# A change to a kernel

A Trainium2 kernel in raw Bass. Each change is traced through the code before it is run; then its result is given, and at the end why.

## The inputs

From the reference program:

~~~python
kernel_name = 'mk_conv_preact_d2_conv_nhwc64_r2_83c83b'
~~~

The reference program's inputs, by name, type and shape:

~~~text
x: float32 [32, 64, 32, 32]
L0_conv_qkv_w: float32 [64, 192]
L0_conv_qkv_b: float32 [192]
L0_conv_proj_w: float32 [64, 64]
L0_conv_proj_b: float32 [64]
L0_conv_meta_w1: float32 [2, 128]
L0_conv_meta_b1: float32 [128]
L0_conv_meta_w2: float32 [128, 4]
L0_conv_meta_b2: float32 [4]
L0_conv_tau: float32 [4]
L0_conv_ln1_g: float32 [64]
L0_conv_ln1_b: float32 [64]
L0_conv_ln2_g: float32 [64]
L0_conv_ln2_b: float32 [64]
L0_conv_ffn_w1: float32 [64, 256]
L0_conv_ffn_b1: float32 [256]
L0_conv_ffn_w2: float32 [256, 64]
L0_conv_ffn_b2: float32 [64]
L1_conv_conv_w: float32 [16, 64]
L1_conv_W1: float32 [448, 448]
L1_conv_b1: float32 [448]
L1_conv_W2: float32 [448, 448]
L1_conv_b2: float32 [448]
L1_conv_out_w: float32 [64, 7]
~~~

## The kernel

This version passes the check below. Parts that the changes do not touch are left out, as marked.

~~~python
from contextlib import ExitStack
import numpy as np
import concourse.bass as bass
from concourse import mybir
F32 = mybir.dt.float32
U32 = mybir.dt.uint32
ALU = mybir.AluOpType
ACT = mybir.ActivationFunctionType
X = mybir.AxisListType.X
B, C, H, W = 32, 64, 32, 32
PAIRS = B // 2
PIX = H * W
WS, SHIFT, HEADS = 8, 4, 4
DH = C // HEADS
TOK = WS * WS
UNITS = 2 * PAIRS
COLS = 512
WIN = 8
# ... lines 19 to 24 stand in the diff
EXP_LN = "natural_log_exp_and_others"
BLOCKS = 16
TOP = 6
OC = C // 10 + 1
INDIM = TOP * C + TOK
MT = INDIM // 4
OUTDIM = TOK * OC
def after(eng, sem, count, limit=None):
    if isinstance(count, int):
        if limit is not None:
            count = min(count, limit)
        if count <= 0:
            return
    eng.wait_ge(sem, count)
def there(index, limit):
    return not isinstance(index, int) or 0 <= index < limit
def build(nc, x, qkv_w, proj_w, meta_w1, meta_b1, meta_w2, meta_b2, tau, ffn_w1, ffn_b1, ffn_w2,
          conv_w, mlp_w1, mlp_b1, mlp_w2, mlp_b2, out_w, c_vecs, c_consts, c_rel, c_mask, c_iota,
          rec_dram, bias_dram, out):
    with ExitStack() as whole:
        def sb(stack, name, shape, dt=F32):
            return stack.enter_context(nc.sbuf_tensor(name, shape, dt))
        def ps(stack, name, shape):
            return stack.enter_context(nc.psum_tensor(name, shape, F32))
        def sem(stack, name):
            return stack.enter_context(nc.semaphore(name))
        xs = sb(whole, "xs", [128, PAIRS, PIX])
        consts = sb(whole, "consts", [128, 3 * 128 + HEADS])
        ident, sum_head, sum_image = (consts[:, 128 * n:128 * (n + 1)] for n in range(3))
        delta = consts[:, 3 * 128:]
        vecs = sb(whole, "vecs", [128, 9])
# ... lines 56 to 75 stand in the diff
                       .then_inc(n["rowsum"], 1)
                if there(p - 1, PAIRS):
                    after(eng, n["square"], p)
                    after(eng, n["var"], p - 2)
# ... lines 80 to 93 stand in the diff
                       .then_inc(n["mean"], 1)
                if there(p - 1, PAIRS):
                    after(eng, n["sqsum"], p)
                    after(eng, n["ln"], p - 2)
                    eng.matmul(var_ps[1 - k][:, 0:W], mean_group[:, :], sqsum[:, 1 - k],
                               start=True, stop=True).then_inc(n["var"], 1)
            def scalar(eng, p, k):
                if there(p, PAIRS):
                    after(eng, n["centred"], p + 1)
                    after(eng, n["sqsum"], p - 1)
                    eng.activation(square[:, k], dst[:, p], ACT.Square).then_inc(n["square"], 1)
                if there(p - 1, PAIRS):
                    after(eng, n["var"], p)
                    after(eng, n["normed"], p - 2)
                    eng.activation(lnvar[:, 1 - k], var_ps[1 - k][:, 0:W], ACT.Ln, bias=eps[:, 0:1])\
                       .then_inc(n["ln"], 1)
                    eng.wait_ge(n["ln"], p)
                    eng.activation(rstd[:, 1 - k], lnvar[:, 1 - k], ACT.Exp, scale=-0.5)\
                       .then_inc(n["rstd"], 1)
            def pool(eng, p, k):
                if there(p, PAIRS):
                    after(eng, n["rstd"], p + 1)
                    after(eng, n["square"], p + 1)
# ... lines 117 to 131 stand in the diff
                step(eng, PAIRS + 1, 1)
            return n, run, vector, tensor, scalar, pool, rstd
        fw1 = sb(whole, "fw1", [128, 2, 2, 128])
        fw2_in, fw2 = (sb(whole, n, [128, 2, C]) for n in ("fw2_in", "fw2"))
        fb1 = sb(whole, "fb1", [128, 2])
        forward_in = sem(whole, "forward_in")
        attention = whole.enter_context(ExitStack())
        eps = sb(whole, "eps", [128, 2])
        wqkv = sb(attention, "wqkv", [128, 3, 128])
        wq, wk, wv = (wqkv[:, n] for n in range(3))
        wp = sb(attention, "wp", [128, 128])
        bp = sb(attention, "bp", [128, 1])
        head_scale = sb(attention, "head_scale", [128, HEADS])
        bias_tab = sb(attention, "bias_tab", [128, 4, 2, HEADS, TOK])
        with ExitStack() as stage:
            consts_in = sem(stage, "consts_in")
            w_in = sem(stage, "w_in")
            zeroed = sem(stage, "zeroed")
            chain = sem(stage, "chain")
            hid_ps_ready = sem(stage, "hid_ps_ready")
            hid_ready = sem(stage, "hid_ready")
            bias_ps_ready = sem(stage, "bias_ps_ready")
            bias_rows_ready = sem(stage, "bias_rows_ready")
            bias_out = sem(stage, "bias_out")
            bias_in = sem(stage, "bias_in")
            bp_mean = sem(stage, "bp_mean")
            x_in = [sem(stage, f"x_in{k}") for k in range(2)]
# ... lines 159 to 178 stand in the diff
                     (mw2[:, :], meta_w2), (mb2[:, :], column(meta_b2))]
            for lo, hi in HALVES:
                loads += [(wqkv[lo:hi, :, lo:hi], qkv_w.rearrange("c (t n) -> c t n", t=3)), (pw[lo:hi, :], proj_w)]
            loads += [(mask[:, :, :, :], c_mask),
                      (tau_sb[:, :], tau.rearrange("(a n) -> a n", a=1).broadcast_to([128, HEADS]))]
            x_pairs = x.rearrange("(a p) c h w -> a c p (h w)", a=2)
# ... lines 185 to 213 stand in the diff
                    def load_pair(i, k):
                        after(sp, x_in[k], 32 * i)
                        for a, (lo, hi) in enumerate(HALVES):
                            sp.dma_start(xs[lo:hi, 2 * i + k], x_pairs[a, :, 2 * i + k]).then_inc(x_in[k], 16)
                    sp.dma_start(consts[:, :], c_consts).then_inc(consts_in, 16)
                    load_pair(0, 0)
                    load_pair(0, 1)
                    with sp.Fori(1, PAIRS // 2) as i:
                        load_pair(i, 0)
                        load_pair(i, 1)
                    sp.wait_ge(bias_rows_ready, CHUNKS)
                    sp.dma_start(bias_dram, bias_rows[:, :, :].rearrange("h n m -> h (n m)")).then_inc(bias_out, 16)
                    sp.wait_ge(bias_out, 16)
                    for lo, hi in HALVES:
                        sp.dma_start(bias_q[lo:hi], bias_dram.rearrange("h (q k) -> q h k", k=TOK)).then_inc(bias_in, 16)
                @block.scalar
                def _(act):
                    act.preload_act_table_set(EXP_LN)
                    act.wait_ge(zeroed, 1)
# ... lines 233 to 239 stand in the diff
                    pool.memset(wp[:, :], 0.0).then_inc(zeroed, 1)
                    gn_run(pool, gn_p)
                @block.vector
                def _(dve):
                    links = [0]
                    def link(ins):
                        links[0] += 1
                        ins.then_inc(chain, 1)
                        dve.wait_ge(chain, links[0])
                    link(dve.memset(eps[:, 0:1], 1e-5))
                    link(dve.memset(eps[:, 1:2], NORM_FLOOR))
# ... lines 251 to 267 stand in the diff
                            last = dve.tensor_tensor(
                                bias_tab[:, kind, w], bias_q[:, :, :],
                                mask[:, kind, w].unsqueeze(1).broadcast_to([128, HEADS, TOK]), ALU.add)
                    link(last)
# ... lines 272 to 279 stand in the diff
                r = 16 * j + WS * wi + SHIFT
                rows = [(r, 0, WS)] if r + WS <= H else [(r, 0, H - r), (0, H - r, WS)]
                for r0, t0, t1 in rows:
                    yield r0, 4, wi, t0, t1, 0, 3, 0, 8
                    yield r0, 28, wi, t0, t1, 3, 4, 0, 4
                    yield r0, 0, wi, t0, t1, 3, 4, 4, 8
        def piece(image, windows, r0, c0, wi, t0, t1, w0, w1, x0, x1):
            img = image.rearrange("c (h w) -> c h w", w=W)[:, r0:r0 + t1 - t0, c0:c0 + (w1 - w0) * (x1 - x0)]
            win = windows.rearrange("c (i j y x) -> c i y j x", i=2, j=4, y=WS)[:, wi, t0:t1, w0:w1, x0:x1]
            return img.rearrange("c h (j x) -> c h j x", x=x1 - x0), win
        forward_loads = [(fw1[lo:hi, a], ffn_w1.rearrange("c (m h) -> c m h", m=2)) for a, (lo, hi) in enumerate(HALVES)]
        forward_loads += [(fw2_in[:, :, :], ffn_w2.rearrange("(m h) c -> h m c", m=2)), (fb1[:, :], ffn_b1)]
        with ExitStack() as stage:
            s = {k: sem(stage, k) for k in (
# ... lines 294 to 318 left out
            zero = sem(stage, "zero")
            forward_zero = sem(stage, "forward_zero")
# ... lines 321 to 331 left out
            def tensor_slot(pe, u, j, q, g):
# ... lines 333 to 364 left out
                if q == 2 and there(u - 2, UNITS):
                    after(pe, s["q_sq_ready"], u + 3, UNITS)
                    after(pe, s["heads_copied"], u - 1)
                    pe.matmul(qn_ps[:, :], wp[:, :], ob[:, :], start=True, stop=True).then_inc(s["proj_ps"], 1)
# ... lines 369 to 410 left out
            def scalar_slot(act, u, j, q, g):
# ... lines 412 to 422 left out
                if q == 0 and there(u - 2, UNITS):
                    after(act, s["mixed"], 4 * u - 4)
                    after(act, s["proj_ps"], u - 2)
                    act.activation(ob[:, :], o_ps[:, :], ACT.Identity, bias=bv).then_inc(s["heads_copied"], 1)
                if q == 0 and there(u + 1, UNITS):
                    after(act, s["q_norm_ps"], u + 2)
                    after(act, s["q_spread"], u + 1)
                    act.activation(rq[:, :], qn_ps[:, :], ACT.Ln, bias=eps[:, 1:2]).then_inc(s["q_ln"], 1)
                    after(act, s["k_norm_ps"], u + 2)
                    after(act, s["k_scaled"], u + 1)
                    act.activation(rk[:, :], kn_ps[:, :], ACT.Ln, bias=eps[:, 1:2]).then_inc(s["k_ln"], 1)
# ... lines 434 to 437 left out
                if q == 1 and there(u + 2, UNITS):
                    after(act, s["q_ps_ready"], u + 3)
                    after(act, s["q_spread"], u + 1)
                    act.activation(q_sb[j][:, :], qn_ps[:, :], ACT.Identity, bias=bq).then_inc(s["q_ready"], 1)
                    after(act, s["q_norm_ps"], u + 2)
                    act.activation(q_sq[:, :], qn_ps[:, :], ACT.Square, bias=bq).then_inc(s["q_sq_ready"], 1)
# ... lines 444 to 446 left out
                    act.activation(k_sb[j][:, :], kn_ps[:, :], ACT.Identity, bias=bk).then_inc(s["k_ready"], 1)
                if q == 2 and there(u - 2, UNITS):
# ... lines 449 to 452 left out
                    act.activation(cc[j][:, :], qn_ps[:, :], ACT.Identity, bias=bp[:, 0:1]).then_inc(s["centred"], 1)
# ... lines 454 to 456 left out
                if q == 3 and there(u - 2, UNITS):
                    after(act, s["var_ps_ready"], u - 1)
                    after(act, s["scaled"], u - 2)
                    act.activation(rs[:, :], vv_ps[:, :], ACT.Ln, bias=eps[:, 0:1]).then_inc(s["var_ln"], 1)
                    act.wait_ge(s["var_ln"], u - 1)
                    act.activation(rs[:, :], rs[:, :], ACT.Exp, scale=-0.5).then_inc(s["rstd_ready"], 1)
                if q == 3 and there(u + 1, UNITS):
                    after(act, s["xw_ready"], u + 3 if j == 1 else u + 2, UNITS)
                    act.activation(xu[:, u + 1], xw[1 - j][:, :], ACT.Identity, bias=b1).then_inc(s["xw_saved"], 1)
            def vector_slot(dve, u, j, q, g):
# ... lines 467 to 478 left out
                if q == 0 and there(u + 2, UNITS):
                    after(dve, s["v_ps_ready"], u + 1)
                    after(dve, s["xw_saved"], u + 1)
                    pair = (u + 2) // 2 if isinstance(u, int) else (u - j) // 2 + 1
# ... lines 483 to 486 left out
                if there(n, DUOS):
                    after(dve, s["exped"], n + 1)
                    after(dve, s["row_recip"], n - 1)
                    dve.tensor_reduce(sm[:, (q - 1) % 2], sc[:, (4 * j + q - 1) % 8].rearrange("c w h k -> c (w h) k"),
                                      X, ALU.add).then_inc(s["row_sum"], 1)
                if q == 3 and there(u - 3, UNITS):
                    after(dve, s["xw_saved"], u - 2)
                    after(dve, s["scaled"], u - 2)
                    dve.scalar_tensor_tensor(xu[:, u - 3], cc[1 - j][:, :], g1, xu[:, u - 3], ALU.mult, ALU.add)\
                       .then_inc(s["normed"], 1)
# ... lines 497 to 506 left out
                if q == 1 and there(u + 1, UNITS):
# ... lines 508 to 510 left out
                    dve.tensor_tensor(k_sb[1 - j][:, :], k_sb[1 - j][:, :], rk[:, :], ALU.mult).then_inc(s["k_scaled"], 1)
# ... lines 512 to 520 left out
                if there(n, DUOS):
                    dve.wait_ge(s["row_sum"], n + 1)
                    after(dve, s["probs"], n - 1)
                    dve.reciprocal(rs8[:, (q - 1) % 2], sm[:, (q - 1) % 2]).then_inc(s["row_recip"], 1)
            def pool_slot(pool, u, j, q, g):
                n = g - 2
                if there(n, DUOS):
                    after(pool, s["row_recip"], n + 1)
                    t = sc[:, (4 * j + q - 2) % 8].rearrange("c w h k -> c (w h) k")
                    pool.tensor_tensor(t, t, rs8[:, q % 2].unsqueeze(2).broadcast_to([128, 2 * HEADS, TOK]),
                                       ALU.mult).then_inc(s["probs"], 1)
# ... lines 532 to 535 left out
                if there(g, DUOS):
                    after(pool, s["row_max"], g + 1)
                    t = sc[:, 4 * j + q].rearrange("c w h k -> c (w h) k")
                    pool.tensor_tensor(t, t, mx[:, q % 2].unsqueeze(2).broadcast_to([128, 2 * HEADS, TOK]),
                                       ALU.subtract).then_inc(s["shifted"], 1)
                if q == 0 and there(u - 3, UNITS):
                    after(pool, s["rstd_ready"], u - 2)
                    pool.tensor_tensor(cc[1 - j][:, :], cc[1 - j][:, :], rs[:, :], ALU.mult).then_inc(s["scaled"], 1)
                if q == 1 and there(u + 2, UNITS):
                    after(pool, s["k_ready"], u + 3)
                    after(pool, s["k_norm_ps"], u + 2)
                    pool.tensor_tensor(k_sq[:, :], k_sb[j][:, :], k_sb[j][:, :], ALU.mult).then_inc(s["k_sq_ready"], 1)
            with nc.Block() as block:
                @block.tensor
                def _(pe):
                    pe.wait_ge(zero, 2)
                    units(pe, tensor_slot)
                @block.scalar
                def _(act):
                    act.preload_act_table_set(EXP_LN)
                    act.wait_ge(zero, 2)
                    units(act, scalar_slot)
                @block.vector
                def _(dve):
                    dve.memset(qd[0][:, :, :, :], 0.0)
                    dve.memset(qd[1][:, :, :, :], 0.0).then_inc(zero, 1)
                    dve.wait_ge(zero, 2)
                    units(dve, vector_slot)
                @block.sync
                def _(sp):
                    sp.wait_ge(forward_zero, 1)
                    for dst, src in forward_loads:
                        sp.dma_start(dst, src).then_inc(forward_in, 16)
                @block.gpsimd
                def _(pool):
                    pool.memset(fw1[:, :, :, :], 0.0).then_inc(forward_zero, 1)
                    pool.memset(vd[0][:, :, :, :], 0.0)
# ... lines 573 to 582 stand in the diff
            fsum = sb(stage, "fsum", [128, 2, 2])
            fb2 = sb(stage, "fb2", [128, 1])
            hs = sb(stage, "hs", [128, 2, 4, COLS])
            cc = sb(stage, "fcc", [128, 4, COLS])
            csq = sb(stage, "fcsq", [128, 2, COLS])
            rs = sb(stage, "frs", [128, 2, COLS])
            upd = sb(stage, "upd", [128, 2, COLS])
            xr = sb(stage, "xr", [128, 2, PIX])
            h_ps = [ps(stage, f"h_ps{m}", [128, COLS]) for m in range(4)]
            c_ps = [ps(stage, f"c_ps{m}", [128, COLS]) for m in range(2)]
            v_ps = [ps(stage, f"v_ps{m}", [128, COLS]) for m in range(2)]
            def steps(eng, step):
# ... lines 595 to 603 left out
            def tensor_step(pe, u, k):
                if there(u, UNITS):
                    for m in range(4):
                        after(pe, s["gelu"], 4 * u - 3 + m)
                        pe.matmul(h_ps[m][:, :], fw1[:, m % 2, m // 2], xu[:, u], start=True, stop=True).then_inc(s["hid_ps"], 1)
                if there(u - 1, UNITS):
                    after(pe, s["centred"], u - 2)
                    if isinstance(u, int) and u == 1:
                        pe.wait_ge(s["chain"], FORWARD_LINKS)
                    for m in range(4):
                        after(pe, s["gelu"], 4 * u - 3 + m)
                        lo, hi = HALVES[m % 2]
                        last = pe.matmul(c_ps[(k - 1) % 2][lo:hi, :], fw2[:, m // 2], hs[:, (k - 1) % 2, m],
                                         start=(m < 2), stop=(m >= 2))
                    last.then_inc(s["out_ps"], 1)
                if there(u - 2, UNITS):
                    after(pe, s["centred"], u - 1)
                    after(pe, s["ln"], u - 3)
                    pe.matmul(v_ps[k % 2][:, :], mean_image, csq[:, k % 2], start=True, stop=True)\
                      .then_inc(s["var_ps"], 1)
            def scalar_step(act, u, k):
                if there(u, UNITS):
                    for m in range(4):
                        after(act, s["hid_ps"], 4 * u + m + 1)
                        after(act, s["out_ps"], u - 1)
                        act.activation(hs[:, k % 2, m], h_ps[m][:, :], ACT.Gelu, bias=fb1[:, m // 2:m // 2 + 1])\
                           .then_inc(s["gelu"], 1)
                if there(u - 1, UNITS):
# ... lines 632 to 635 left out
                    act.activation(csq[:, (k - 1) % 2], c_ps[(k - 1) % 2][:, :], ACT.Square, bias=fb2[:, 0:1])\
                       .then_inc(s["centred"], 1)
                if k % 2 == 1 and there(u - 3, UNITS):
                    act.preload_act_table_set(EXP_LN)
                    for d in (3, 2):
                        after(act, s["var_ps"], u - d + 1)
                        after(act, s["normed"], u - d - 1)
                        act.activation(rs[:, (k - d) % 2], v_ps[(k - d) % 2][:, :], ACT.Ln, bias=eps[:, 0:1])\
                           .then_inc(s["ln"], 1)
                    for d in (3, 2):
                        act.wait_ge(s["ln"], u - d + 1)
                        act.activation(rs[:, (k - d) % 2], rs[:, (k - d) % 2], ACT.Exp, scale=-0.5)\
                           .then_inc(s["rstd"], 1)
            def vector_step(dve, u, k):
                if k % 2 == 1 and there(u - 3, UNITS):
                    for d in (3, 2):
                        after(dve, s["rstd"], u - d + 1)
                        dve.tensor_tensor(cc[:, (k - d) % 4], cc[:, (k - d) % 4], rs[:, (k - d) % 2], ALU.mult)\
                           .then_inc(s["normed"], 1)
                    for d in (3, 2):
                        dve.wait_ge(s["normed"], u - d + 1)
                        after(dve, s["skipped"], u - d - 1)
                        dve.scalar_tensor_tensor(upd[:, (k - d) % 2], cc[:, (k - d) % 4], g2, xu[:, u - d],
                                                 ALU.mult, ALU.add).then_inc(s["update"], 1)
                    pair = (u - 3) // 2 if isinstance(u, int) else (u - k) // 2 + (k - 3) // 2
                    kp = ((k - 3) // 2) % 2
                    for d in (3, 2):
                        j = 3 - d
                        if j == 0:
                            after(dve, s["x_biased"], pair + 1)
                        dve.wait_ge(s["update"], u - d + 1)
                        for pc in gather_pieces(j):
                            img, win = piece(xr[:, kp], upd[:, (k - d) % 2], *pc)
# ... lines 669 to 674 stand in the diff
                    sp.dma_start(xr[lo:hi, k], x_pairs[a, :, p]).then_inc(x_back[k], 16)
            def pool_pair(pool, i, k):
                after(pool, x_back[k], 32 * (i + 1))
                pool.tensor_tensor(xr[:, k], xr[:, k], b2.broadcast_to([128, PIX]), ALU.add).then_inc(s["x_biased"], 1)
            def in_pairs(eng, step, n=PAIRS // 2):
                step(0)
                with eng.Fori(1, n) as i:
                    step(i)
# ... lines 683 to 691 stand in the diff
                    links = [0]
                    def link(ins):
                        links[0] += 1
                        ins.then_inc(s["chain"], 1)
                        dve.wait_ge(s["chain"], links[0])
                    dve.wait_ge(forward_in, 16 * len(forward_loads))
                    link(dve.tensor_reduce(fsum[:, :, 0], fw2_in[:, :, :], X, ALU.add))
                    link(dve.tensor_scalar(fsum[:, :, 1], fsum[:, :, 0], -1.0 / C, None, ALU.mult))
                    link(dve.tensor_tensor(fw2[:, :, :], fw2_in[:, :, :],
                                           fsum[:, :, 1].unsqueeze(2).broadcast_to([128, 2, C]), ALU.add))
                    dve.wait_ge(s["b2_mean"], 1)
                    link(dve.tensor_tensor(fb2[:, :], ffn_bias, c_ps[0][:, 0:1], ALU.subtract))
# ... lines 704 to 711 left out
                def _(act):
                    act.wait_ge(forward_in, 16 * len(forward_loads))
                    act.wait_ge(s["chain"], FORWARD_LINKS)
                    steps(act, scalar_step)
        ys = xs
# ... lines 717 to 719 left out
        tail_in = sem(whole, "tail_in")
        tail_zero = sem(whole, "tail_zero")
        w1 = sb(whole, "w1", [128, TOP // 2, INDIM])
        w1s = sb(whole, "w1s", [128, INDIM])
        w2 = sb(whole, "w2", [MT, 4, OUTDIM])
        mb = sb(whole, "mb", [MT, 4])
        mb2r = sb(whole, "mb2r", [1, OUTDIM])
        one = sb(whole, "one", [1, 128])
        ow = sb(whole, "ow", [128, 128])
        iota = sb(whole, "iota", [128, TOK])
        PICKS = 32
        r = sb(whole, "r", [128, 2, 64, PICKS])
        st_t = sb(whole, "st_t", [128, 2, 256])
        tail_loads = [(iota[:, :], c_iota),
                      (w1[:, :, :], mlp_w1[0:TOP * C].rearrange("(s k) n -> k s n", k=2 * C)),
                      (w2[:, :, :], mlp_w2.rearrange("(m k) n -> k m n", k=MT)), (mb[:, :], mlp_b1),
                      (mb2r[:, :], mlp_b2.rearrange("(a n) -> a n", a=1))]
# ... lines 737 to 749 stand in the diff
                if not there(p, PAIRS):
                    return
                after(pool, n2["rstd"], p + 1)
                after(pool, n2["square"], p + 1)
                after(pool, s["turned"], 4 * (p - 1))
                shape = [128, 4, WS, WS]
                for gy in range(4):
                    last = pool.tensor_tensor(
                        ynow[:, k].rearrange("c (y x h w) -> c y x h w", y=4, x=4, h=WS)[:, gy],
                        ys[:, p].rearrange("c (y h x w) -> c y x h w", y=4, x=4, h=WS)[:, gy],
                        rstd2[:, k].rearrange("c (x w) -> c x w", x=4).unsqueeze(2).broadcast_to(shape), ALU.mult)
                last.then_inc(n2["normed"], 1)
            def tensor_turn(pe, p, k):
# ... lines 763 to 767 left out
                for b in range(4):
                    after(pe, s["turn_copied"], 4 * m - 3 + b)
                    for c in range(2):
                        last = pe.matmul(turn_ps[b][:, c], blocks(k, 2 * b + c), turn[:, 2 * b + c],
                                         start=True, stop=True)
                    last.then_inc(s["turned"], 1)
            def scalar_turn(act, p, k):
                gn_a(act, p, k)
                m = p - 2
                if not there(m, PAIRS):
                    return
                for b in range(4):
                    after(act, s["turned"], 4 * m + 1 + b)
                    act.activation(yt[:, m, 2 * b:2 * b + 2], turn_ps[b][:, :, 0:128], ACT.Copy)
                    act.activation(raw_scores[:, m, 2 * b:2 * b + 2], turn_ps[b][:, :, 128:TURN], ACT.Copy)\
                       .then_inc(s["turn_copied"], 1)
# ... lines 784 to 813 stand in the diff
                    act.preload_act_table_set(EXP_LN)
# ... lines 815 to 821 stand in the diff
                "own", "rows", "exped", "pick", "picked_t", "picked_a", "picked_b", "st_t", "st_copied", "gathered",
                "gathered_copied", "feat_ps", "feat_a", "feat_b", "hid_ps", "hid", "rec_ps", "rec", "mixed",
                "added", "stored")}
            rec_out = [sem(stage, f"rec_out{h}") for h in range(2)]
            rec_in = [sem(stage, f"rec_in{h}") for h in range(2)]
            e = sb(stage, "e", [128, 4, TOK])
            pr, st, cm = (sb(stage, n, [128, 4, TOK]) for n in ("pr", "st", "cm"))
            esum = sb(stage, "esum", [128, 4])
            top = sb(stage, "top", [128, 4, 8])
            tidx = sb(stage, "tidx", [128, 4, 8], U32)
            tidf = sb(stage, "tidf", [128, 4, 8])
            zeros = sb(stage, "zeros", [128, TOK])
            sel = sb(stage, "sel", [128, TOP, 4, TOK])
# ... lines 835 to 841 stand in the diff
            def spread_picks(copy, n, t, half, b):
                lo, hi = HALVES[b]
                return copy(
                    r[lo:hi, t, :, 2 * (TOP * b + 3 * half):2 * (TOP * b + 3 * half + 3)]
                    .rearrange("c p (s a) -> c s p a", a=2),
                    psb[n % 2][lo:hi, 0:384].rearrange("c (s p a) -> c s p a", s=3, a=2))
            def spread_feat(copy, n, a):
                lo, hi = HALVES[a]
                src = psb[6 + n % 2][lo:hi, :].rearrange("c (m x) -> c m x", x=PICKS)[:, :, 0:4 * TOP]
                src = src.rearrange("c m (b s q a) -> c m b s q a", b=2, q=2, a=2)
                for q, (q_lo, q_hi) in enumerate(HALVES):
                    last = copy(feat[q_lo:q_hi, :, a, 32 * n:32 * (n + 1)].rearrange("c s (m b) -> c m b s", b=2),
                                src[:, :, :, :, q, a])
                return last
            with nc.Block() as block:
                @block.sync
                def _(sp):
                    for i, t in enumerate(ROW_TILES):
                        sp.wait_ge(s["rec"], i + 1)
                        sp.dma_start(rec_dram[128 * t:128 * (t + 1), :], rec[:, t]).then_inc(rec_out[i // 2], 16)
# ... lines 862 to 864 left out
                        sp.wait_ge(rec_out[h], 32)
                        for a in range(2):
                            rows = slice(256 * a + 128 * h, 256 * a + 128 * (h + 1))
                            sp.dma_start(grid[OC * a:OC * (a + 1), 8 * h:8 * (h + 1)]
                                         .rearrange("o p (g l) -> o (p g) l", l=TOK),
                                         rec_dram[rows].rearrange("r (o l) -> o r l", l=TOK)).then_inc(rec_in[h], 16)
                    out_pairs = out.rearrange("(a p) c h w -> a c p (h w)", a=2)
                    def store(p):
                        sp.wait_ge(s["added"], 2 * p + 2)
                        for a, (lo, hi) in enumerate(HALVES):
                            sp.dma_start(out_pairs[a, :, p], x1[lo:hi, p]).then_inc(s["stored"], 16)
# ... lines 876 to 878 left out
                    sp.wait_ge(s["stored"], 32 * PAIRS)
                @block.vector
                def _(dve):
                    links = [0]
                    def link(ins):
                        links[0] += 1
                        ins.then_inc(s["pick"], 1)
                        dve.wait_ge(s["pick"], links[0])
# ... lines 887 to 927 left out
                    for b, (lo, hi) in enumerate(HALVES):
                        last = dve.tensor_copy(st_t[lo:hi].rearrange("c a (n b) -> c a n b", b=2)[:, :, :, b],
                                               psb[2][lo:hi, 0:256].rearrange("c (n a) -> c a n", a=2))
# ... lines 931 to 934 left out
                    for i, t in enumerate(ROW_TILES):
                        dve.wait_ge(s["rec_ps"], i + 1)
                        dve.tensor_copy(rec[:, t], psb[4 + i][:, 0:OUTDIM]).then_inc(s["rec"], 1)
                    def add(p):
                        for half in range(2):
                            dve.wait_ge(s["mixed"], 2 * p + half + 1)
# ... lines 941 to 948 stand in the diff
                        return act.activation(dst, src, ACT.Copy)
                    act.preload_act_table_set(EXP_LN)
                    for t in range(2):
                        act.wait_ge(s["rows"], t + 1)
# ... lines 953 to 969 left out
                    for m in range(4):
                        act.wait_ge(s["hid_ps"], m + 1)
                        act.activation(hid[:, m], psb[m][0:MT, :], ACT.Relu, bias=mb[:, m:m + 1]).then_inc(s["hid"], 1)
                @block.tensor
                def _(pe):
                    pe.wait_ge(s["own"], 1)
                    for t in range(2):
                        pe.transpose(psb[t][:, 0:128], scores[:, 8 * t:8 * t + 8].rearrange("c p g a -> c (p g a)"),
                                     ident).then_inc(s["rows"], 1)
# ... lines 979 to 1018 left out
                    for m in range(4):
# ... lines 1020 to 1023 left out
                        pe.matmul(psb[m][0:MT, :], w1s[:, cols], st_t[:, :, :].rearrange("c a n -> c (a n)"),
                                  start=False, stop=True).then_inc(s["hid_ps"], 1)
                    pe.wait_ge(s["hid"], 4)
                    for i, t in enumerate(ROW_TILES):
                        for m in range(4):
                            pe.matmul(psb[4 + i][:, 0:OUTDIM], hid[:, m, 128 * t:128 * (t + 1)], w2[:, m],
                                      start=(m == 0), stop=False)
                        pe.matmul(psb[4 + i][:, 0:OUTDIM], one[:, :], mb2r[:, :], start=False, stop=True)\
                          .then_inc(s["rec_ps"], 1)
                    def mix(p):
                        for half in range(2):
                            after(pe, s["added"], 2 * p - 1 + half)
                            for y in range(2):
                                blk = grid[:, p].rearrange("o (y x h w) -> o y h x w", y=4, x=4, h=8)[:, 2 * half + y]
                                last = pe.matmul(psb[half][:, 256 * y:256 * (y + 1)], ow[:, :], blk,
                                                 start=True, stop=True)
                            last.then_inc(s["mixed"], 1)
# ... lines 1041 to 1048 stand in the diff
    ident = np.eye(128, dtype=np.float32)
    head = (rows[:, None] // DH == rows[None, :] // DH).astype(np.float32)
    image = (rows[:, None] // C == rows[None, :] // C).astype(np.float32)
    delta = ((rows[:, None] % C) // DH == np.arange(HEADS)[None, :]).astype(np.float32)
    at = np.arange(WS)
    coords = np.stack(np.meshgrid(at, at, indexing="ij"), 0).reshape(2, -1)
    rel = (coords[:, :, None] - coords[:, None, :]).reshape(2, -1).astype(np.float32)
    rel = (np.sign(rel) * np.log1p(np.abs(rel))).astype(np.float32).reshape(2, -1, COLS)
    mask = np.zeros((128, 4, 2, TOK), np.float32)
# ... lines 1058 to 1095 left out
~~~

## The check

Each version is built for the chip and then run in the instruction-level simulator with its race detector on. The run must end, and the outputs must be finite and agree with the reference within bounds. A version can fail by a data race, a semaphore race, a deadlock, NaN or inf, wrong values, a read of memory that it has not written, or a refusal by the build. The simulator fills memory that was never written with NaN and refuses most reads of bytes that still belong to an earlier tile.

## Change 1, to the kernel above

~~~diff
--- before.py
+++ after.py
@@ -19,6 +19,7 @@
 DUOS = 4 * UNITS
 FFN = 4 * C
 META = 128
+CHUNKS = TOK * TOK // COLS
 NORM_FLOOR = 1e-18
 HALVES = ((0, 64), (64, 128))
 ACT_HEADS, POOL_HEADS = range(0, 3), range(3, 4)
@@ -56,20 +57,21 @@
         bq, bk, bv, proj_bias, g1, b1, g2, b2, ffn_bias = (vecs[:, n:n + 1] for n in range(9))
         mean_image = sb(whole, "mean_image_sb", [128, 128])[:, :]
         mean_group = sb(whole, "mean_group", [128, 128])
-        def group_norm(stage, tag, src, dst, arrive, copy_out=None):
+        def columns(a):
+            return a.rearrange("c (h w) -> c w h", w=W)
+        def group_norm(stage, tag, src, dst, arrive=None, means=None):
             n = {k: sem(stage, f"{tag}_{k}") for k in
                  ("rowsum", "mean", "centred", "square", "sqsum", "var", "ln", "rstd", "normed")}
-            rowsum = sb(stage, f"{tag}_rowsum_sb", [128, 2, W])
             sqsum = sb(stage, f"{tag}_sqsum_sb", [128, 2, W])
             lnvar = sb(stage, f"{tag}_lnvar_sb", [128, 2, W])
             rstd = sb(stage, f"{tag}_rstd_sb", [128, 2, W])
             square = sb(stage, f"{tag}_square_sb", [128, 2, PIX])
-            mean_ps = [ps(stage, f"{tag}_mean_ps{k}", [128, COLS]) for k in range(2)]
+            if means is None:
+                rowsum = sb(stage, f"{tag}_rowsum_sb", [128, 2, W])
+                mean_ps = [ps(stage, f"{tag}_mean_ps{k}", [128, COLS]) for k in range(2)]
             var_ps = [ps(stage, f"{tag}_var_ps{k}", [128, COLS]) for k in range(2)]
-            def columns(a):
-                return a.rearrange("c (h w) -> c w h", w=W)
             def vector(eng, p, k):
-                if there(p + 1, PAIRS):
+                if there(p + 1, PAIRS) and means is None:
                     arrive(eng, p + 1, 1 - k)
                     after(eng, n["mean"], p)
                     eng.tensor_reduce(rowsum[:, 1 - k], columns(src[:, p + 1]), X, ALU.add)\
@@ -80,14 +82,15 @@
                     eng.tensor_reduce(sqsum[:, 1 - k], columns(square[:, 1 - k]), X, ALU.add)\
                        .then_inc(n["sqsum"], 1)
                 if there(p, PAIRS):
-                    after(eng, n["mean"], p + 1)
+                    after(eng, n["mean"], p + 1 if means is None else 1)
+                    mean = mean_ps[k][:, 0:W] if means is None else means[:, p]
                     eng.tensor_tensor(
                         dst[:, p].rearrange("c (h w) -> c h w", w=W),
                         src[:, p].rearrange("c (h w) -> c h w", w=W),
-                        mean_ps[k][:, 0:W].unsqueeze(1).broadcast_to([128, H, W]),
+                        mean.unsqueeze(1).broadcast_to([128, H, W]),
                         ALU.subtract).then_inc(n["centred"], 1)
             def tensor(eng, p, k):
-                if there(p + 1, PAIRS):
+                if there(p + 1, PAIRS) and means is None:
                     after(eng, n["rowsum"], p + 2)
                     after(eng, n["centred"], p)
                     eng.matmul(mean_ps[1 - k][:, 0:W], mean_group[:, :], rowsum[:, 1 - k], start=True, stop=True)\
@@ -117,15 +120,22 @@
                     v = dst[:, p].rearrange("c (h w) -> c h w", w=W)
                     eng.tensor_tensor(v, v, rstd[:, k].unsqueeze(1).broadcast_to([128, H, W]),
                                       ALU.mult).then_inc(n["normed"], 1)
-            def run(eng, step, beside=lambda eng, i, k: None):
-                def two(i):
+            def run(eng, step, early=None, beside=None):
+                def two(i, beside=None):
                     for k in range(2):
                         step(eng, 2 * i + k, k)
-                        beside(eng, i, k)
+                        if beside:
+                            beside(eng, 2 * i + k - 4)
                 step(eng, -1, 1)
                 two(0)
                 two(1)
-                with eng.Fori(2, PAIRS // 2 - 1) as i:
+                if early:
+                    early(eng)
+                split = 2 + CHUNKS // 2 if beside else 2
+                if beside:
+                    with eng.Fori(2, split) as i:
+                        two(i, beside)
+                with eng.Fori(split, PAIRS // 2 - 1) as i:
                     two(i)
                 two(PAIRS // 2 - 1)
                 step(eng, PAIRS, 0)
@@ -159,20 +169,18 @@
             pw = sb(stage, "pw", [128, C])
             small = sb(stage, "small", [128, 2])
             tau_sb = sb(stage, "tau_sb", [128, HEADS])
-            rel = sb(stage, "rel", [2, TOK * TOK // COLS, COLS])
+            rel = sb(stage, "rel", [2, CHUNKS, COLS])
             mw1 = sb(stage, "mw1", [2, META])
             mb1 = sb(stage, "mb1", [META, 1])
             mw2 = sb(stage, "mw2", [META, HEADS])
             mb2 = sb(stage, "mb2", [HEADS, 1])
             mask = sb(stage, "mask", [128, 4, 2, TOK])
             hid = sb(stage, "hid", [META, COLS])
-            bias_rows = sb(stage, "bias_rows", [HEADS, TOK * TOK // COLS, COLS])
+            bias_rows = sb(stage, "bias_rows", [HEADS, CHUNKS, COLS])
             bias_q = sb(stage, "bias_q", [128, HEADS, TOK])
             hid_ps = ps(stage, "hid_ps", [128, COLS])
             bias_ps = ps(stage, "bias_ps", [128, COLS])
             bp_ps = ps(stage, "bp_ps", [128, COLS])
-            CHUNKS = TOK * TOK // COLS
-            assert CHUNKS == PAIRS // 2
             def column(v):
                 return v.rearrange("(c a) -> c a", a=1)
             loads = [(vecs[:, :], c_vecs), (rel[:, :, :], c_rel), (mw1[:, :], meta_w1), (mb1[:, :], column(meta_b1)),
@@ -185,29 +193,22 @@
             def x_arrives(eng, p, k):
                 after(eng, x_in[k], ((p - k) // 2 + 1) * 32)
             n1, gn_run, gn_v, gn_t, gn_a, gn_p, _ = group_norm(stage, "gn1", xs, xs, x_arrives)
-            def bias_tensor(pe, i, k):
-                if k == 0:
-                    after(pe, hid_ready, i)
-                    if isinstance(i, int):
-                        pe.wait_ge(w_in, 16 * len(loads))
-                    pe.matmul(hid_ps[:, :], mw1[:, :], rel[:, i], start=True, stop=True)\
-                      .then_inc(hid_ps_ready, 1)
-                else:
-                    after(pe, hid_ready, i + 1)
-                    after(pe, bias_rows_ready, i)
-                    pe.matmul(bias_ps[0:HEADS, :], mw2[:, :], hid[:, :], start=True, stop=True)\
-                      .then_inc(bias_ps_ready, 1)
-            def bias_scalar(act, i, k):
-                if k == 0:
-                    if isinstance(i, int):
-                        act.wait_ge(w_in, 16 * len(loads))
-                    after(act, hid_ps_ready, i + 1)
-                    after(act, bias_ps_ready, i)
-                    act.activation(hid[:, :], hid_ps[:, :], ACT.Relu, bias=mb1[:, 0:1]).then_inc(hid_ready, 1)
-                else:
-                    after(act, bias_ps_ready, i + 1)
-                    act.activation(bias_rows[:, i], bias_ps[0:HEADS, :], ACT.Identity,
-                                   bias=mb2[:, 0:1]).then_inc(bias_rows_ready, 1)
+            def bias_tensor(pe, c):
+                pe.matmul(hid_ps[:, :], mw1[:, :], rel[:, c], start=True, stop=True).then_inc(hid_ps_ready, 1)
+                pe.wait_ge(hid_ready, c + 1)
+                pe.matmul(bias_ps[0:HEADS, :], mw2[:, :], hid[:, :], start=True, stop=True)\
+                  .then_inc(bias_ps_ready, 1)
+            def bias_scalar(act, c):
+                act.wait_ge(hid_ps_ready, c + 1)
+                act.activation(hid[:, :], hid_ps[:, :], ACT.Relu, bias=mb1[:, 0:1]).then_inc(hid_ready, 1)
+                act.wait_ge(bias_ps_ready, c + 1)
+                act.activation(bias_rows[:, c], bias_ps[0:HEADS, :], ACT.Identity,
+                               bias=mb2[:, 0:1]).then_inc(bias_rows_ready, 1)
+            def weights_there(eng):
+                eng.wait_ge(w_in, 16 * len(loads))
+            def prepare_tensor(pe):
+                weights_there(pe)
+                pe.matmul(bp_ps[:, 0:1], mean_image, proj_bias, start=True, stop=True).then_inc(bp_mean, 1)
             with nc.Block() as block:
                 @block.sync
                 def _(sp):
@@ -233,7 +234,7 @@
                     for dst, src in loads:
                         act.dma_start(dst, src).then_inc(w_in, 16)
                     act.wait_ge(chain, 4)
-                    gn_run(act, gn_a, beside=bias_scalar)
+                    gn_run(act, gn_a, early=weights_there, beside=bias_scalar)
                 @block.gpsimd
                 def _(pool):
                     pool.memset(wqkv[:, :, :], 0.0)
@@ -251,17 +252,18 @@
                     dve.wait_ge(consts_in, 16)
                     link(dve.tensor_scalar(mean_image, sum_image, 1.0 / C, None, ALU.mult))
                     link(dve.tensor_scalar(mean_group[:, :], sum_image, 1.0 / (C * H), None, ALU.mult))
-                    gn_run(dve, gn_v)
-                    dve.wait_ge(w_in, 16 * len(loads))
-                    link(dve.tensor_scalar(tau_sb[:, :], tau_sb[:, :], 0.01, None, ALU.max))
-                    link(dve.reciprocal(tau_sb[:, :], tau_sb[:, :]))
-                    link(dve.tensor_tensor(head_scale[:, :], tau_sb[:, :], delta, ALU.mult))
-                    link(dve.tensor_reduce(small[:, 0:1], pw[:, :], X, ALU.add))
-                    link(dve.tensor_scalar(small[:, 1:2], small[:, 0:1], -1.0 / C, None, ALU.mult))
-                    for lo, hi in HALVES:
-                        link(dve.tensor_scalar(wp[lo:hi, lo:hi], pw[lo:hi, :], small[lo:hi, 1:2], None, ALU.add))
-                    dve.wait_ge(bp_mean, 1)
-                    link(dve.tensor_tensor(bp[:, :], proj_bias, bp_ps[:, 0:1], ALU.subtract))
+                    def prepare(dve):
+                        weights_there(dve)
+                        link(dve.tensor_scalar(tau_sb[:, :], tau_sb[:, :], 0.01, None, ALU.max))
+                        link(dve.reciprocal(tau_sb[:, :], tau_sb[:, :]))
+                        link(dve.tensor_tensor(head_scale[:, :], tau_sb[:, :], delta, ALU.mult))
+                        link(dve.tensor_reduce(small[:, 0:1], pw[:, :], X, ALU.add))
+                        link(dve.tensor_scalar(small[:, 1:2], small[:, 0:1], -1.0 / C, None, ALU.mult))
+                        for lo, hi in HALVES:
+                            link(dve.tensor_scalar(wp[lo:hi, lo:hi], pw[lo:hi, :], small[lo:hi, 1:2], None, ALU.add))
+                        dve.wait_ge(bp_mean, 1)
+                        link(dve.tensor_tensor(bp[:, :], proj_bias, bp_ps[:, 0:1], ALU.subtract))
+                    gn_run(dve, gn_v, early=prepare)
                     dve.wait_ge(bias_in, 32)
                     for kind in range(4):
                         for w in range(2):
@@ -272,8 +274,7 @@
                 @block.tensor
                 def _(pe):
                     pe.wait_ge(chain, 4)
-                    gn_run(pe, gn_t, beside=bias_tensor)
-                    pe.matmul(bp_ps[:, 0:1], mean_image, proj_bias, start=True, stop=True).then_inc(bp_mean, 1)
+                    gn_run(pe, gn_t, early=prepare_tensor, beside=bias_tensor)
         xu = xs[:, :, :].rearrange("c p (j n) -> c (p j) n", j=2)
         def gather_pieces(j):
             for wi in range(2):
@@ -573,10 +574,14 @@
                     pool.memset(vd[1][:, :, :, :], 0.0).then_inc(zero, 1)
                     units(pool, pool_slot)
         attention.close()
+        TURN = 128 + 4
+        turn = sb(whole, "turn", [128, 8, TURN])
+        cw_in = sb(whole, "cw_in", [128, BLOCKS])
+        rowsums = sb(whole, "rowsums", [128, PAIRS, W])
         x1 = sb(whole, "x1", [128, PAIRS, PIX])
         with ExitStack() as stage:
             s = {k: sem(stage, "f_" + k) for k in (
-                "chain", "hid_ps", "gelu", "out_ps", "centred", "var_ps", "ln", "rstd", "normed",
+                "w_in", "zero", "chain", "hid_ps", "gelu", "out_ps", "centred", "var_ps", "ln", "rstd", "normed",
                 "update", "skipped", "b2_mean", "x_biased", "done")}
             FORWARD_LINKS = 4
             x_back = [sem(stage, f"x_back{k}") for k in range(2)]
@@ -669,6 +674,8 @@
                             dst, _ = piece(x1[:, pair], upd[:, (k - d) % 2], *pc)
                             last = dve.tensor_tensor(dst, img, win, ALU.add)
                         last.then_inc(s["skipped"], 1)
+                    dve.wait_ge(s["skipped"], u - 1)
+                    dve.tensor_reduce(rowsums[:, pair], columns(x1[:, pair]), X, ALU.add)
             def sync_pair(sp, p, k):
                 after(sp, s["skipped"], 2 * p - 2)
                 for a, (lo, hi) in enumerate(HALVES):
@@ -683,9 +690,22 @@
             with nc.Block() as block:
                 @block.sync
                 def _(sp):
+                    for lo, hi in HALVES:
+                        sp.dma_start(cw_in[lo:hi, :], conv_w).then_inc(s["w_in"], 16)
                     in_pairs(sp, lambda i: (sync_pair(sp, 2 * i, 0), sync_pair(sp, 2 * i + 1, 1)))
                 @block.gpsimd
                 def _(pool):
+                    pool.memset(turn[:, :, :], 0.0).then_inc(s["zero"], 1)
+                    pool.wait_ge(s["zero"], 1)
+                    pool.wait_ge(s["w_in"], 32)
+                    pool.tensor_copy(turn[:, :, 0:128], ident.unsqueeze(1).broadcast_to([128, 8, 128]))\
+                        .then_inc(s["zero"], 1)
+                    for a, (lo, hi) in enumerate(HALVES):
+                        pool.wait_ge(s["zero"], 2 + a)
+                        pool.tensor_copy(
+                            turn[lo:hi, :, 128:TURN].rearrange("c g (b a) -> c g b a", a=2)[:, :, :, a],
+                            cw_in[lo:hi, :].rearrange("c (g b) -> c g b", b=2)).then_inc(s["zero"], 1)
+                    pool.wait_ge(s["zero"], 4)
                     in_pairs(pool, lambda i: (pool_pair(pool, i, 0), pool_pair(pool, i, 1)))
                 @block.vector
                 def _(dve):
@@ -737,13 +757,12 @@
         for a, (lo, hi) in enumerate(HALVES):
             tail_loads += [(w1s[lo:hi, :], mlp_w1[TOP * C:INDIM]), (ow[OC * a:OC * (a + 1), lo:hi], out_w)]
         with ExitStack() as stage:
-            s = {k: sem(stage, "y_" + k) for k in ("w_in", "zero", "turned", "turn_copied")}
-            TURN = 128 + 4
-            turn = sb(stage, "turn", [128, 8, TURN])
-            cw_in = sb(stage, "cw_in", [128, BLOCKS])
+            s = {k: sem(stage, "y_" + k) for k in ("turned", "turn_copied", "means_ps")}
             ynow = sb(stage, "ynow", [128, 2, PIX])
             turn_ps = [ps(stage, f"turn_ps{k}", [128, 2, TURN]) for k in range(4)]
-            n2, gn_run, gn_v, gn_t, gn_a, gn_p, rstd2 = group_norm(stage, "gn2", x1, ys, lambda eng, p, k: None)
+            means = sb(stage, "means", [128, PAIRS, W])
+            means_ps = ps(stage, "means_ps", [128, COLS])
+            n2, gn_run, gn_v, gn_t, gn_a, gn_p, rstd2 = group_norm(stage, "gn2", x1, ys, means=means)
             def blocks(k, gp):
                 return ynow[:, k, 128 * gp:128 * (gp + 1)]
             def pool_scale(pool, p, k):
@@ -784,30 +803,21 @@
             with nc.Block() as block:
                 @block.sync
                 def _(sp):
-                    for lo, hi in HALVES:
-                        sp.dma_start(cw_in[lo:hi, :], conv_w).then_inc(s["w_in"], 16)
                     sp.wait_ge(tail_zero, 1)
                     for dst, src in tail_loads:
                         sp.dma_start(dst, src).then_inc(tail_in, 16)
                 @block.gpsimd
                 def _(pool):
                     pool.memset(ow[:, :], 0.0).then_inc(tail_zero, 1)
-                    pool.memset(turn[:, :, :], 0.0).then_inc(s["zero"], 1)
-                    pool.wait_ge(s["zero"], 1)
-                    pool.wait_ge(s["w_in"], 32)
-                    pool.tensor_copy(turn[:, :, 0:128], ident.unsqueeze(1).broadcast_to([128, 8, 128]))\
-                        .then_inc(s["zero"], 1)
-                    for a, (lo, hi) in enumerate(HALVES):
-                        pool.wait_ge(s["zero"], 2 + a)
-                        pool.tensor_copy(
-                            turn[lo:hi, :, 128:TURN].rearrange("c g (b a) -> c g b a", a=2)[:, :, :, a],
-                            cw_in[lo:hi, :].rearrange("c (g b) -> c g b", b=2)).then_inc(s["zero"], 1)
                     gn_run(pool, pool_scale)
                     pool.memset(one[:, :], 1.0)
                     pool.memset(st_t[:, :, :], 0.0)
                     pool.memset(r[:, :, :, :], 0.0).then_inc(tail_zero, 1)
                 @block.vector
                 def _(dve):
+                    dve.wait_ge(s["means_ps"], 1)
+                    dve.tensor_copy(means[:, :, :].rearrange("c p w -> c (p w)"), means_ps[:, :])\
+                       .then_inc(n2["mean"], 1)
                     gn_run(dve, gn_v)
                 @block.scalar
                 def _(act):
@@ -815,7 +825,8 @@
                     gn_run(act, scalar_turn)
                 @block.tensor
                 def _(pe):
-                    pe.wait_ge(s["zero"], 4)
+                    pe.matmul(means_ps[:, :], mean_group[:, :], rowsums[:, :, :].rearrange("c p w -> c (p w)"),
+                              start=True, stop=True).then_inc(s["means_ps"], 1)
                     gn_run(pe, tensor_turn)
         with ExitStack() as stage:
             s = {k: sem(stage, "t_" + k) for k in (
@@ -835,7 +846,7 @@
             picked = [sb(stage, f"picked{k}", [128, 4, 128]) for k in range(2)]
             feat = sb(stage, "feat", [128, TOP // 2, 2, 256])
             hid = sb(stage, "mlp_hid", [MT, 4, COLS])
-            rec = sb(stage, "rec_sb", [128, 4, OUTDIM])
+            rec = r[:, :, :, :].rearrange("c t n x -> c (t n x)")[:, 0:4 * OUTDIM].rearrange("c (t n) -> c t n", t=4)
             grid = yt.rearrange("o p g n -> o p (g n)")
             psb = [ps(stage, f"bank{k}", [128, COLS]) for k in range(8)]
             ROW_TILES = (0, 2, 1, 3)
@@ -941,8 +952,10 @@
                             v = x1[:, p, COLS * half:COLS * (half + 1)]
                             dve.tensor_tensor(v, v, psb[half][:, :], ALU.add).then_inc(s["added"], 1)
                     add(0)
-                    with dve.Fori(1, PAIRS) as p:
-                        add(p)
+                    add(1)
+                    with dve.Fori(1, PAIRS // 2) as i:
+                        add(2 * i)
+                        add(2 * i + 1)
                 @block.scalar
                 def _(act):
                     def copy(dst, src):
@@ -1041,8 +1054,10 @@
                     for h in range(2):
                         pe.wait_ge(rec_in[h], 32)
                         mix(8 * h)
-                        with pe.Fori(8 * h + 1, 8 * (h + 1)) as p:
-                            mix(p)
+                        mix(8 * h + 1)
+                        with pe.Fori(4 * h + 1, 4 * (h + 1)) as i:
+                            mix(2 * i)
+                            mix(2 * i + 1)
 N_PICK = 13
 def shape_constants():
     rows = np.arange(128)
~~~

### Trace

**Step 1. The hunks in order.**
- `CHUNKS` becomes global (4096/512 = 8).
- `columns` moves out of `group_norm`, which gains `means`. With it set, there is no `rowsum`, no `mean_ps` and no mean matmul.
- `run` gains `early`, and `beside` now takes one chunk index.
- The gn1 stage gets new `bias_tensor`, `bias_scalar`, `weights_there` and `prepare`. Semaphores touched: `w_in`, `hid_ps_ready`, `hid_ready`, `bias_ps_ready`, `bias_rows_ready`, `bp_mean`, `chain`.
- `turn`, `cw_in` and `rowsums` are allocated in `whole`. Their fill and the row sums move into the forward block.
- gn2 uses `means` and `means_ps`.
- `rec` becomes a view of `r`.
- `add` and `mix` are unrolled by two.

**Step 2. Trip counts of `run`.** With `beside`, `split = 2 + 4 = 6`. Trips i = 2..5 give c = `2 * i + k - 4`: 0,1 at i=2, 2,3 at i=3, and 6,7 at i=5. That is eight chunks. Then `Fori(6, 7)` runs i=6 and `two(7)` follows. Engines without `beside` run `Fori(2, 7)`. Each engine covers p = -1..17 once.

**Step 3. `bias_ps` lost its wait. Can PE overwrite it while ACT reads?** The old `after(pe, bias_rows_ready, i)` is gone. For c=1, PE issues the second matmul after `pe.wait_ge(hid_ready, c + 1)`, value 2. The second increment of `hid_ready` comes from ACT's Relu of chunk 1, queued behind the `bias_rows[:, 0]` activation. The Trainium skill's PSUM page gives ScalarE a strict FIFO queue, and an engine-attached update fires on completion, so the read of chunk 0 is over. The printed `scalar_turn` uses the same form: two activations read `turn_ps[b]` and only the second increments.

**Step 4. `hid` and `hid_ps`.** PE rewrites `hid_ps` for c=1 after having waited for `hid_ready` ≥ 1 in chunk 0, which is the read. ACT rewrites `hid` for c=1 after `bias_ps_ready` ≥ 1 in chunk 0, which is PE's read of `hid`. Chunk 7 works the same way with 7 and 8. Weights: PE passes `weights_there` in `prepare_tensor`, ACT passes it through `early`.

**Step 5. Does the tighter coupling lock?** At p=4, PE finishes its step and waits for ACT's bias part, which comes after ACT step 4. ACT step 4 needs `centred` ≥ 5 and `var` ≥ 4. `centred` 5 is DVE step 4, needing `mean` 5 (PE step 3) and `square` 4 (ACT step 3). `var` 4 is PE step 4, which precedes PE's bias part. No arrow returns to the waiting matmul.

**Step 6. `prepare` on DVE, run early.** It comes after DVE steps -1..3. `bp_mean` is raised by PE after its steps through 3, whose largest needs are `rowsum` ≥ 5, `centred` ≥ 3, `sqsum` ≥ 3, all supplied by DVE by step 3. PE then needs only `w_in`, whose DMAs ACT issues before `gn_run`. Is `wp` zeroed before DVE writes it? ACT waits for `zeroed` before issuing the loads and DVE waits for all of them, so the memset is ordered first. `chain` continues 5, 6, ... with DVE as its only incrementer; PE and ACT want only ≥ 4, set up before.

**Step 7. Row sums in the forward block.** The reduce sits after both d passes. At u=3, units 0 and 1 have incremented `skipped` to 2, and the wait is `u - 1` = 2. At u=17 it is 16, for units up to 15. At u=33 it is 32 and pair = 15. The wait covers the same-engine read-after-write on `x1[:, pair]`. Output `[128, 32]` matches the reduced `c w h` view. Pairs 0..15 all get sums, provided the unseen `steps` driver visits odd u through 33, which the `skipped` counts for the last pair also require. The reduce has no increment; its reader is PE in the next `nc.Block`. The code already hands `x1` across that same boundary with no semaphore waited on in the next block, so the block end carries that order.

**Step 8. `turn` moved.** Pool: memset gives `zero` 1, the ident copy gives 2, a=0 waits for 2 and gives 3, a=1 waits for 3 and gives 4, then `wait_ge(zero, 4)`. `cw_in` is awaited with 32 from two DMAs issued by sync before its pair loads. The removed PE wait in gn2 is replaced by this finished wait plus the block boundary. Pool starts `x_biased` later, but none of what it waits on needs `x_biased`.

**Step 9. gn2.** PE's `means_ps` takes `mean_group` times `rowsums`, 16·32 = 512 columns, one full bank. DVE waits for `means_ps` ≥ 1, copies to `means`, raises `n2["mean"]` to 1, and `after(..., 1)` holds the first subtraction. `mean_group` carries 1/(C·H), the right scale for sums over h. The conditional never evaluates the undefined `mean_ps`. With PE no longer pacing it, does DVE overrun something? `square` and `sqsum` keep their `square` and `var` waits, and `dst[:, p]` is a fresh slot per p. Banks: 4 + 1 + 2, down from 8.

**Step 10. Space.** In the tail, `turn` 4224 + `cw_in` 64 + `rowsums` 2048 = 6336 bytes come in, while `rec` at 4·448·4 = 7168 goes: 832 less than the passing version at that peak. The printed tensors of the forward stage come to about 188,200 bytes. The gn2 stage grows by 2048 + 2048 - 256 bytes to roughly 198,200 plus the small unseen lines, below the limit of about 208 KiB.

**Step 11. `rec` over `r`.** It occupies elements 0..1791 of 4096. Could DVE write it while picks in `r` are still being read? The write waits for `rec_ps`, raised by PE after `hid` ≥ 4. `hid` needs all `hid_ps`, built from `feat`, which is spread from the matmul results. The lines that read `r` are left out, but the purpose of `r` puts its use before `feat`, and an earlier PE matmul completes in program order. The memset is in the previous block. The `c (t n) -> c t n` view keeps `rec[:, t]` at 448 elements.

**Step 12. Unrolled tail.** DVE: 0, 1, then i=1..7 gives 2..15. PE h=0: 0, 1, then i=1..3 gives 2..7; h=1: 8, 9, then i=5..7 gives 10..15. `added` ≥ `2 * p - 1 + half` still frees `psb[half]`: at p=9, half 0 needs 17, and 17 additions include pair 8 half 0.

**Step 13. Weighing.** No printed line fails. The riskiest new access is `rec` written over `r`; `dve.wait_ge(s["rec_ps"], i + 1)` closes it, with the readers unseen. The dropped `bias_ps` wait comes next, closed by `pe.wait_ge(hid_ready, c + 1)`. The version is expected to pass.

Verdict before the run: it passes the check (chance of passing: 86 in 100).

### Result

The version passed the check.

## Why change 1 passed

A near version failed with a data race:

~~~text
RaceCondition: Serialization hazard (Pool instruction with Q7 core 0 reading SBUF partitions 64-79 then Pool instruction with Q7 core 4 reading SBUF partitions 64-79): the earlier instruction is Pool instruction #382 and engine Pool is only synchronized with Pool instructions through #381 when the current instruction issues; two Q7 cores both reading, or both writing, the same 16 SBUF partitions at the same time can corrupt data and hang the Pool engine (seen on trn2 hardware). Make the Pool engine wait for the earlier instruction's completion before it issues the current one.
Earlier instruction:
[cut]
~~~

From that version to this one:

~~~diff
--- before.py
+++ after.py
@@ -706,4 +706,5 @@
                             turn[lo:hi, :, 128:TURN].rearrange("c g (b a) -> c g b a", a=2)[:, :, :, a],
                             cw_in[lo:hi, :].rearrange("c (g b) -> c g b", b=2)).then_inc(s["zero"], 1)
+                    pool.wait_ge(s["zero"], 4)
                     in_pairs(pool, lambda i: (pool_pair(pool, i, 0), pool_pair(pool, i, 1)))
                 @block.vector
~~~

The easiest place to break is the `turn` fill, now placed on Pool directly before `pool_pair`. For a=1, `pool.tensor_copy` reads `cw_in[lo:hi, :]` at partitions 64 to 127. Pool's cores are counted from the operand's start partition, so core 0 reads 64-79. The first `pool_pair` is a `tensor_tensor` over `xr[:, k]` and `b2`, starting at partition 0, where core 4 reads 64-79. Its wait on `x_back[k]` covers a DMA and says nothing about Pool's own copy.

The last copy raises `zero` to 4, and `pool.wait_ge(s["zero"], 4)` holds Pool until then. The near version differs only by lacking that line. Its message names exactly core 0 and then core 4 reading partitions 64-79, with Pool synchronized only up to the instruction before the earlier one. That fits `wait_ge(s["zero"], 2 + a)`, which reaches only 3, the ident copy and the a=0 copy. The pair is likely these two instructions, since the message's listing is cut.

The deciding rule, two cores reading the same 16 partitions at once, comes from the message. The Trainium skill's GPSIMD page supports the mechanism: consecutive Pool instructions are no barrier between cores. Inside the fill, the waits for 1, 2 and 3 order the earlier steps.

The trace in hindsight. Step 8 holds the deciding line but uses it for another purpose: it counts `zero` up to 4 and credits the wait with replacing PE's removed wait. It never asks which Q7 cores read partitions 64-79 in the a=1 copy and in `pool_pair`, so the real risk stayed unexamined, and step 13 ranked `rec` and `bias_ps` as the riskiest places instead.

The recounted values hold: chunks 0 to 7, `skipped` 2, 16 and 32, the 6336 and 7168 bytes, `added` 17. 

Step 7 leans on the left-out `steps` driver, step 10 on unseen small tensors, step 11 on unseen readers of `r`. The pass settles these for the checker only; `rec` over `r` on a chip is not run.

To carry over. When Pool work on a partition range starting at 64 is placed before full-width Pool work, check that a wait or an explicit drain makes Pool know the earlier instruction's completion first; here the first wait on the DMA semaphore `x_back[k]` does not give that order.
